# A change to a kernel

A Trainium2 kernel in raw Bass. Each change is traced through the code before it is run; then its result is given, and at the end why.

## The inputs

From the reference program:

~~~python
kernel_name = 'mk_xattn_seq_d2_seqx_r4_78b9ad'
~~~

The reference program's inputs, by name, type and shape:

~~~text
x: float32 [16, 128, 512]
ctx_2048: float32 [16, 128, 512]
L0_xattn_ln1_w: float32 [512]
L0_xattn_ln1_b: float32 [512]
L0_xattn_ln2_w: float32 [512]
L0_xattn_ln2_b: float32 [512]
L0_xattn_maa_x: float32 [512]
L0_xattn_maa_w1: float32 [512, 160]
L0_xattn_maa_w2: float32 [5, 32, 512]
L0_xattn_maa_stack: float32 [5, 512]
L0_xattn_time_decay: float32 [512]
L0_xattn_decay_w1: float32 [512, 64]
L0_xattn_decay_w2: float32 [64, 512]
L0_xattn_faaaa: float32 [32, 16]
L0_xattn_Wr: float32 [512, 512]
L0_xattn_Wk: float32 [512, 512]
L0_xattn_Wv: float32 [512, 512]
L0_xattn_Wg: float32 [512, 512]
L0_xattn_Wo: float32 [512, 512]
L0_xattn_gn_w: float32 [512]
L0_xattn_gn_b: float32 [512]
L0_xattn_ffn_maa_k: float32 [512]
L0_xattn_ffn_maa_r: float32 [512]
L0_xattn_ffn_Wk: float32 [512, 512]
L0_xattn_ffn_Wr: float32 [512, 512]
L0_xattn_ffn_Wv: float32 [512, 512]
L1_xattn_ln1_scale: float32 [512]
L1_xattn_ln1_offset: float32 [512]
L1_xattn_wq1: float32 [512, 2048]
L1_xattn_bq1: float32 [2048]
L1_xattn_wk1: float32 [512, 2048]
L1_xattn_bk1: float32 [2048]
L1_xattn_wv1: float32 [512, 2048]
L1_xattn_bv1: float32 [2048]
L1_xattn_wo1: float32 [2048, 512]
L1_xattn_bo1: float32 [512]
L1_xattn_bias_k1: float32 [1, 1, 16, 128]
L1_xattn_bias_v1: float32 [1, 1, 16, 128]
L1_xattn_ln2_scale: float32 [512]
L1_xattn_ln2_offset: float32 [512]
L1_xattn_wq2: float32 [512, 2048]
L1_xattn_bq2: float32 [2048]
L1_xattn_wk2: float32 [512, 2048]
L1_xattn_bk2: float32 [2048]
L1_xattn_wv2: float32 [512, 2048]
L1_xattn_bv2: float32 [2048]
L1_xattn_wo2: float32 [2048, 512]
L1_xattn_bo2: float32 [512]
L1_xattn_bias_k2: float32 [1, 1, 16, 128]
L1_xattn_bias_v2: float32 [1, 1, 16, 128]
L1_xattn_ln_mlp_scale: float32 [512]
L1_xattn_ln_mlp_offset: float32 [512]
L1_xattn_w_fc1: float32 [512, 2048]
L1_xattn_b_fc1: float32 [2048]
L1_xattn_w_fc2: float32 [2048, 512]
L1_xattn_b_fc2: float32 [512]
~~~

## The kernel

This version passes the check below. Parts that the changes do not touch are left out, as marked.

~~~python
import math
from contextlib import ExitStack
import numpy as np
import concourse.bass as bass
from concourse import mybir
ALU = mybir.AluOpType
ACT = mybir.ActivationFunctionType
AX = mybir.AxisListType.X
F32 = mybir.dt.float32
FR = mybir.dt.float32r
P = 128
B, L, E = 16, 128, 512
EC = E // P
NQ = B // 4
QT = 4 * L
HS = 16
EPS = 1e-5
NH, KD = 16, 128
F = 2048
SCALE = float(KD) ** -0.5
LORA = 32
# ... lines 22 to 24 left out
VEC = {n: i * EC for i, n in enumerate(VEC_NAMES)}
NV = len(VEC_NAMES) * EC
class Steps:
    def __init__(self, engine, sem, base=0):
        self.engine, self.sem, self.base, self.n = engine, sem, base, 0
    def link(self, instruction):
        self.n += 1
        instruction.then_inc(self.sem, 1)
        self.engine.wait_ge(self.sem, self.base + self.n)
# ... lines 34 to 43 left out
        ins = v.bn_aggr(mv[:, b, :], stats[:, b, :])
    ins.then_inc(stats_ready, 1)
def layernorm_dve(v, x4, xn4, stats, mv, std, rstd, bn_done, stats_ready, std_ready, xn0_ready, n, link):
    layernorm_stats(v, x4, stats, mv, rstd, bn_done, stats_ready, n)
    v.wait_ge(std_ready, n + 1)
    link(v.reciprocal(rstd[:, :], std[:, :]))
    for b in range(4):
        v.tensor_scalar(xn4[:, b, :], x4[:, b, :], mv[:, b, 0:1], rstd[:, b:b + 1], ALU.subtract,
                        ALU.mult).then_inc(xn0_ready, 1)
def time_mix(nc, io, x2, common):
    MIX = [None, 1, 2, 0, 3, 4]
    STEPS = 32
    with ExitStack() as ctx:
        def sb(n, s, d=F32):
            return ctx.enter_context(nc.sbuf_tensor("tm_" + n, s, d))
# ... lines 59 to 63 left out
        def ps(n, s):
            return ctx.enter_context(nc.psum_tensor("tm_" + n, s, F32))
        def sem(n):
            return ctx.enter_context(nc.semaphore("tm_" + n))
        vec, ident, eps, xq, xres, raw = [common[n] for n in ("vec", "ident", "eps", "xq", "xres", "raw")]
# ... lines 69 to 85 left out
        stats = sb("stats", [P, 4, 6])
        mv = sb("mv", [P, 4, 2])
        std = sb("std", [P, 4])
        rstd = sb("rstd", [P, 4])
# ... lines 90 to 112 left out
        first_in, const_in = sem("first_in"), sem("const_in")
        wv_in, wkr_in, spread_in, late_in = sem("wv_in"), sem("wkr_in"), sem("spread_in"), sem("late_in")
        w_hi_ready, w_ready = sem("w_hi_ready"), sem("w_ready")
        x_in = [sem("x_in%d" % b) for b in range(2)]
        s0_in, res_in, res_added = sem("s0_in"), sem("res_in"), sem("res_added")
        x2_out, cm_first_in = common["x2_out"], common["cm_first_in"]
        ready, pad_ready = sem("ready"), sem("pad_ready")
        ln_step, stats_ready, std_ready, xn0_ready = sem("ln_step"), sem("stats_ready"), sem("std_ready"), sem("xn0_ready")
        xnT_full, xn_ready, sx_ready = sem("xnT_full"), sem("xn_ready"), sem("sx_ready")
# ... lines 122 to 149 left out
        FIRST = (("vec", vec), ("ident", ident), ("prev1", prev), ("lora1", lora1), ("dec1", dec1))
        N_FIRST = 16 * len(FIRST)
# ... lines 152 to 156 left out
        def _(sp):
            def load_x(q, b):
                sp.dma_start(xq[:, b, :], io["x"][bass.ds(q * 4 + b, 1)].rearrange("a t e -> (a t) e")).then_inc(x_in[b // 3], 16)
            for b in range(4):
                load_x(0, b)
            for name, tile in FIRST:
                sp.dma_start(tile[:], io[name]).then_inc(first_in, 16)
            sp.dma_start(wv[:], io["l0w"][0]).then_inc(wv_in, 16)
            sp.dma_start(raw_lora2, io["lora2r"][:, 0:4, :]).then_inc(spread_in, 16)
            sp.dma_start(raw_lora2_last, io["lora2r"][:, 4:5, :]).then_inc(spread_in, 16)
            for name, tile in CONSTS:
                sp.dma_start(tile[:], io[name]).then_inc(const_in, 16)
            def store(q):
                sp.wait_ge(res_added, q * 4 + 4)
                sp.dma_start(x2[bass.ds(q * 4, 4)].rearrange("b t e -> t b e"), xres[:]).then_inc(x2_out, 16)
            def load_rows(q):
                sp.wait_ge(xn0_ready, q * 4)
# ... lines 174 to 185 left out
            for q in range(NQ):
                sp.wait_ge(x2_out, q * 16 + 16)
                sp.dma_start(xres[:], io["x"][bass.ds(q * 4, 4)].rearrange("b t e -> t b e")).then_inc(res_in, 16)
                if q < NQ - 2:
                    load_rows(q + 2)
                if q < NQ - 1:
# ... lines 192 to 198 stand in the diff
                sp.dma_start((wv, wk, wr)[w], io["l0w"][5 + w]).then_inc(cm_first_in, 16)
            store(NQ - 1)
        @block.gpsimd
        def _(gp):
            gp.memset(eps[:], EPS).then_inc(ready, 1)
# ... lines 204 to 209 left out
            def receptance_key(q, f):
# ... lines 211 to 218 left out
                gp.tensor_tensor(quad3(h5[:]), quad3(rr[:, f, :]), kk[:, f, :, 1:L + 1], ALU.mult).then_inc(rk_ready, 1)
            def value_lo(q, c):
                gp.wait_ge(v_hi_ready, q * 3 + c)
                gp.tensor_tensor(quad3(v_lo[:, c % 2, :]), vv[:, c, :, 0:L], quad3(v_hi[:, c % 2, :]), ALU.subtract).then_inc(v_split_ready, 1)
            def bonus(q, f):
# ... lines 224 to 226 left out
                gp.tensor_tensor(quad3(bb[:, f % 2, :]), quad3(ew[:]), vv[:, f, :, 1:L + 1], ALU.mult).then_inc(bonus_used, 1)
            def gate_mix(q, c):
                gp.wait_ge(xg_mixed, q * 4 + (c + 1))
                gp.tensor_tensor(xg[:, c, :], xg[:, c, :], sx[:, c, :], ALU.mult).then_inc(xg_ready, 1)
                gp.wait_ge(xg_ready, q * 8 + (2 * c + 1))
                gp.tensor_tensor(quad3(xg[:, c, :]), quad3(xg[:, c, :]), xn[:, c, :, 1:L + 1], ALU.add).then_inc(xg_ready, 1)
            def add_bonus(q, f):
                gp.wait_ge(att_ready, q * 4 + (f + 1))
                gp.wait_ge(bonus_used, q * 8 + (f * 2 + 2 if f < 3 else 6))
                gp.tensor_tensor(h5[:], h5[:], bb[:, f % 2, :], ALU.add).then_inc(bonus_used, 1)
            gp.wait_ge(w_ready, 1)
            gp.memset(wd[:], 0.0).then_inc(ready, 1)
            for q in range(NQ):
# ... lines 240 to 257 left out
                for t in range(STEPS):
# ... lines 259 to 262 left out
                    gp.tensor_tensor(prod[t % 4], state[t % 2], rr[:, g:g + 1, :].broadcast_to([P, 2, QT]), ALU.mult).then_inc(rs_ready, 1)
# ... lines 264 to 274 left out
        def _(act):
            def roots(q):
                act.wait_ge(stats_ready, q + 1)
                act.activation(std[:, :], mv[:, :, 1], ACT.Sqrt, bias=eps[:]).then_inc(std_ready, 1)
            def norm_apply(q, b):
                if b == 0:
                    act.wait_ge(ln_step, q * 6 + 6)
                act.activation(xa[:, b, :], xq[:, b, :], ACT.Identity, bias=shiftb[:, b:b + 1],
                               scale=rstd[:, b:b + 1]).then_inc(xn0_ready, 1)
            def normalised(q, c):
                act.wait_ge(xnT_full, q * 4 + (c + 1))
                act.activation(xn[:, c, :, 1:L + 1], quad3(xnT[c]), ACT.Identity,
                               bias=vec[:, VEC["ln1_b"] + c:VEC["ln1_b"] + c + 1],
# ... lines 288 to 319 left out
            def body(q, first, last=False):
# ... lines 321 to 357 left out
                def gate_mix(c):
# ... lines 359 to 362 left out
                    act.activation(xg[:, c, :], mx[1][:], ACT.Identity, bias=vec[:, s:s + 1]).then_inc(xg_mixed, 1)
# ... lines 364 to 372 left out
                if first:
                    act.wait_ge(const_in, N_CONST)
# ... lines 375 to 377 left out
                for t in range(STEPS):
# ... lines 379 to 383 left out
                    for f in range(EC):
# ... lines 385 to 401 left out
                        if not last and t == (20, 22, 24, 28)[f]:
                            norm_apply(q + 1, f)
                    if not last and t == 15:
                        roots(q + 1)
            def joint(q):
# ... lines 407 to 410 left out
                attended(q, 3)
                square(q, 3)
                deviation(q, 3)
# ... lines 414 to 419 stand in the diff
            roots(0)
            for b in range(4):
                norm_apply(0, b)
            act.wait_ge(first_in, N_FIRST)
# ... lines 424 to 428 left out
            with act.Fori(1, NQ - 1) as q:
                body(q, False)
                joint(q)
            body(NQ - 1, False, True)
            closing(NQ - 1)
        @block.vector
        def _(v):
            def norm_stats(q, b):
                if b == 0:
                    v.wait_ge(x_in[0], q * 48 + 48)
                elif b == 3:
                    v.wait_ge(x_in[1], q * 16 + 16)
                v.bn_stats(stats[:, b, :], xq[:, b, :]).then_inc(ln_step, 1)
            def norm_gather(q):
                v.wait_ge(ln_step, q * 6 + 4)
                v.memset(rstd[:, :], 1.0)
                for b in range(4):
                    ins = v.bn_aggr(mv[:, b, :], stats[:, b, :])
                ins.then_inc(stats_ready, 1)
            def norm_scale(q):
                v.wait_ge(std_ready, q + 1)
                v.reciprocal(rstd[:, :], std[:, :]).then_inc(ln_step, 1)
            def norm_shift(q):
                v.wait_ge(ln_step, q * 6 + 5)
                v.scalar_tensor_tensor(out=shiftb[:, :], in0=mv[:, :, 0], scalar=-1.0, in1=rstd[:, :],
                                       op0=ALU.mult, op1=ALU.mult).then_inc(ln_step, 1)
            def shift(q):
# ... lines 456 to 459 left out
                for c in range(EC):
                    v.wait_ge(xn_ready, q * 4 + (c + 1))
                    v.tensor_tensor(quad3(sx[:, c, :]), xn[:, c, :, 0:L], xn[:, c, :, 1:L + 1], ALU.subtract).then_inc(sx_ready, 1)
                    m = VEC["maa_x"] + c
                    v.wait_ge(sx_ready, q * 5 + (c + 2))
                    v.scalar_tensor_tensor(out=quad3(xf[:, c, :]), in0=quad3(sx[:, c, :]), scalar=vec[:, m:m + 1],
                                           in1=xn[:, c, :, 1:L + 1], op0=ALU.mult, op1=ALU.add).then_inc(xf_ready, 1)
            def mix(q, j, c, first=False):
# ... lines 468 to 472 left out
                v.scalar_tensor_tensor(out=mx[n % 2][:], in0=mx[n % 2][:], scalar=vec[:, s:s + 1],
                                       in1=sx[:, c, :], op0=ALU.add, op1=ALU.mult).then_inc(mx_scaled, 1)
                v.wait_ge(mx_scaled, q * 16 + own)
                tile = (xf, xv, xk, xr)[j - 1]
                v.tensor_tensor(quad3(tile[:, c, :]), quad3(mx[n % 2][:]), xn[:, c, :, 1:L + 1], ALU.add).then_inc(xf_ready, 1)
# ... lines 478 to 480 left out
            def hidden_lo(q):
                v.wait_ge(hl_hi, q * 2 + 1)
                v.tensor_tensor(h5_split[:, 1, :], h5[:], h5_split[:, 0, :], ALU.subtract).then_inc(hl_lo, 1)
# ... lines 484 to 489 left out
            def gated(q, f):
# ... lines 491 to 493 left out
                b_ = VEC["gn_b"] + f
                v.wait_ge(g_ready, q * 4 + (f + 1))
                v.wait_ge(y_ready, q * 8 + (2 * f + 1))
                v.scalar_tensor_tensor(out=vv[:, f, :, 1:L + 1], in0=quad3(gn[f][:]), scalar=vec[:, b_:b_ + 1],
                                       in1=quad3(gg[:, f, :]), op0=ALU.add, op1=ALU.mult).then_inc(y_ready, 1)
            def residual(q):
                v.wait_ge(res_in, q * 16 + 16)
                for b in range(4):
                    v.wait_ge(wo_full, q * 4 + (b + 1))
                    v.tensor_tensor(xres[:, b, :], xres[:, b, :], vb[:, b, :], ALU.add).then_inc(res_added, 1)
            def body(q, first, last=False):
# ... lines 505 to 513 left out
                for t in range(STEPS):
# ... lines 515 to 520 left out
                    v.tensor_tensor(pair4, pair4, kk[:, g:g + 1, :, 0:L].broadcast_to([P, 2, 4, L]), ALU.mult).then_inc(scanned, 1)
# ... lines 522 to 524 left out
                    for d in range(2):
                        v.tensor_tensor_scan(state[t % 2][:, d, :], wd[:, g].rearrange("p b t -> p (b t)"), pair[:, d, :], 0.0,
                                             ALU.mult, ALU.add).then_inc(scanned, 1)
# ... lines 528 to 536 left out
            def joint(q):
                more = q + 2 < NQ
                if more:
                    norm_stats(q + 2, 0)
                    norm_stats(q + 2, 1)
# ... lines 542 to 545 left out
                if more:
                    norm_stats(q + 2, 2)
                    norm_stats(q + 2, 3)
                    norm_gather(q + 2)
# ... lines 550 to 554 left out
                    mix(q + 1, 1, c)
                mixes(q + 1, 2)
                for c in range(EC):
# ... lines 558 to 565 stand in the diff
            v.memset(std[:], 1.0)
            for b in range(4):
                norm_stats(0, b)
            norm_gather(0)
            norm_scale(0)
            norm_shift(0)
            v.wait_ge(first_in, N_FIRST)
            shift(0)
            v.wait_ge(const_in, N_CONST)
            for f in range(EC):
                u = VEC["faaaa"] + f
                v.tensor_scalar(head_sum_u[:, f, :], head_sum[:], vec[:, u:u + 1], None, ALU.mult)
# ... lines 578 to 580 left out
            v.tensor_tensor(lora2p[32:64, 0:4, :], raw_lora2[32:64], lora2p[32:64, 0:4, :], ALU.subtract)
            v.tensor_tensor(lora2p[32:64, 4:5, :], raw_lora2_last[32:64], lora2p[32:64, 4:5, :], ALU.subtract).then_inc(w_ready, 1)
# ... lines 583 to 587 left out
            for q in range(1, NQ - 1):
# ... lines 589 to 593 left out
        def _(pe):
# ... lines 595 to 603 left out
            def transposes(q, c):
                pe.wait_ge(xn0_ready, q * 4 + 4)
                for b in range(4):
                    ins = pe.transpose(xnT[c][:, b * P:(b + 1) * P], xa[:, b, c * P:(c + 1) * P], ident[:])
                ins.then_inc(xnT_full, 1)
            def lora(q, k, c):
                pe.wait_ge(xf_ready, q * 20 + (c + 1))
                rows = (P, LORA)[k]
# ... lines 612 to 885 left out
            pe.wait_ge(first_in, N_FIRST)
# ... lines 887 to 894 left out
def channel_mix(nc, io, x2, x3, common, early):
    with ExitStack() as ctx:
        def sb(n, s, d=F32):
            return ctx.enter_context(nc.sbuf_tensor("cm_" + n, s, d))
        def ps(n, s):
            return ctx.enter_context(nc.psum_tensor("cm_" + n, s, F32))
        def sem(n):
            return ctx.enter_context(nc.semaphore("cm_" + n))
        vec, ident, eps, prev, xq, xres = [common[n] for n in ("vec", "ident", "eps", "prev0", "xq", "xres")]
        gate, relu, gy = [common["raw"][:, j * EC:(j + 1) * EC, :] for j in range(3)]
# ... lines 905 to 907 left out
        stats = sb("stats", [P, 4, 6])
        mv = sb("mv", [P, 4, 2])
        std = sb("std", [P, 4])
        rstd = sb("rstd", [P, 4])
        lnx = sb("lnx", [P, 4, E])
# ... lines 913 to 916 left out
        x_lo = [sb("xk_lo", [P, EC, QT], FR), sb("xr_lo", [P, EC, QT], FR)]
        k2_hi = sb("k2_hi", [P, EC, QT], FR)
        k2_lo = sb("k2_lo", [P, EC, QT], FR)
# ... lines 920 to 926 stand in the diff
        ln_step, xnT_full, xn_ready, prev_ready = sem("ln_step"), sem("xnT_full"), sem("xn_ready"), sem("prev_ready")
        sx_ready, xf_ready, hi_ready, split_ready = sem("sx_ready"), sem("xf_ready"), sem("hi_ready"), sem("split_ready")
# ... lines 929 to 933 left out
        @block.sync
        def _(sp):
# ... lines 936 to 946 stand in the diff
                    sp.dma_start(early["sv"][:], io["wv"][0]).then_inc(early["wv_in"], 16)
                    sp.dma_start(early["hv"][:], io["head_vec"]).then_inc(early["const_in"], 16)
# ... lines 949 to 955 stand in the diff
        def _(gp):
            gp.memset(rest[:], 0.0).then_inc(x3_out, 16)
        @block.scalar
        def _(act):
            def split_w(j):
                act.wait_ge(first_in, N_FIRST)
                act.activation(w_hi[:, j], raw[j][:], ACT.Copy).then_inc(w_hi_ready, 1)
            def roots(q):
                act.wait_ge(stats_ready, q + 1)
                act.activation(std[:, :], mv[:, :, 1], ACT.Sqrt, bias=eps[:]).then_inc(std_ready, 1)
            def normalised(q):
                act.wait_ge(xnT_full, q + 1)
                for c in range(EC):
                    act.activation(xn[:, c, :, 1:L + 1], tr[:, c, :].rearrange("p (b t) -> p b t", b=4), ACT.Identity,
                                   bias=vec[:, VEC["ln2_b"] + c:VEC["ln2_b"] + c + 1],
                                   scale=vec[:, VEC["ln2_w"] + c:VEC["ln2_w"] + c + 1]).then_inc(xn_ready, 1)
# ... lines 972 to 982 left out
            def gates(q):
                for b in range(4):
# ... lines 985 to 991 stand in the diff
            mix_hi(0, 1)
# ... lines 993 to 999 stand in the diff
                mix_hi(q + 1, 0)
# ... lines 1001 to 1006 stand in the diff
                v.wait_ge(w_hi_ready, j + 1)
                v.tensor_tensor(w_lo[:, j], raw[j][:], w_hi[:, j], ALU.subtract).then_inc(w_ready, 1)
            def link(q):
                def step(ins):
# ... lines 1011 to 1022 stand in the diff
                for c in range(EC):
                    v.wait_ge(xn_ready, q * 4 + (c + 1))
                    v.tensor_tensor(sx[:, c, :].rearrange("p (b t) -> p b t", b=4), xn[:, c, :, 0:L],
                                    xn[:, c, :, 1:L + 1], ALU.subtract).then_inc(sx_ready, 1)
            def mix(q, j, name):
                for c in range(EC):
                    v.wait_ge(sx_ready, q * 4 + (c + 1))
                    m = VEC[name] + c
                    v.scalar_tensor_tensor(out=xf[j][:, c, :].rearrange("p (b t) -> p b t", b=4),
                                           in0=sx[:, c, :].rearrange("p (b t) -> p b t", b=4), scalar=vec[:, m:m + 1],
                                           in1=xn[:, c, :, 1:L + 1], op0=ALU.mult, op1=ALU.add).then_inc(xf_ready, 1)
                for c in range(EC):
                    v.wait_ge(hi_ready, q * 8 + (4 * j + c + 1))
                    v.tensor_tensor(x_lo[j][:, c, :], xf[j][:, c, :], x_hi[j][:, c, :], ALU.subtract).then_inc(split_ready, 1)
            def first_mix():
                v.tensor_copy(xn[:, :, :, 0], prev[:, :, 0:4]).then_inc(prev_ready, 1)
                v.wait_ge(prev_ready, 1)
                for c in range(EC + 1):
                    if c < EC:
                        v.wait_ge(xn_ready, c + 1)
                        v.tensor_tensor(sx[:, c, :].rearrange("p (b t) -> p b t", b=4), xn[:, c, :, 0:L],
                                        xn[:, c, :, 1:L + 1], ALU.subtract).then_inc(sx_ready, 1)
                        v.wait_ge(sx_ready, c + 1)
                        m = VEC["ffn_maa_k"] + c
                        v.scalar_tensor_tensor(out=xf[0][:, c, :].rearrange("p (b t) -> p b t", b=4),
                                               in0=sx[:, c, :].rearrange("p (b t) -> p b t", b=4), scalar=vec[:, m:m + 1],
                                               in1=xn[:, c, :, 1:L + 1], op0=ALU.mult, op1=ALU.add).then_inc(xf_ready, 1)
                    if c > 0:
                        v.wait_ge(hi_ready, c)
                        v.tensor_tensor(x_lo[0][:, c - 1, :], xf[0][:, c - 1, :], x_hi[0][:, c - 1, :], ALU.subtract).then_inc(split_ready, 1)
            def square(q):
                for c in range(EC):
                    v.wait_ge(relu_ready, q * 4 + (c + 1))
                    v.tensor_tensor(xf[0][:, c, :], relu[:, c, :], relu[:, c, :], ALU.mult).then_inc(k2_ready, 1)
                for c in range(EC):
                    v.wait_ge(k2_hi_ready, q * 4 + (c + 1))
                    v.tensor_tensor(k2_lo[:, c, :], xf[0][:, c, :], k2_hi[:, c, :], ALU.subtract).then_inc(k2_split_ready, 1)
            def add(q):
                v.wait_ge(res_in, q * 16 + 16)
                for b in range(4):
                    v.wait_ge(gate_ready, q * 4 + (b + 1))
                    v.wait_ge(y_full, q * 4 + (b + 1))
                    v.tensor_tensor(gy[:, b, :], gate[:, b, :], mm[:, b, :], ALU.mult).then_inc(gated, 1)
# ... lines 1066 to 1072 stand in the diff
            mix(0, 1, "ffn_maa_r")
# ... lines 1074 to 1080 stand in the diff
                mix(q + 1, 0, "ffn_maa_k")
# ... lines 1082 to 1095 stand in the diff
                    if read is not None:
                        pe.wait_ge(gated, read + (f + 1))
                    for c in range(EC):
# ... lines 1099 to 1102 left out
            def receptances(q):
                for b in range(4):
                    for c in range(EC):
                        pe.wait_ge(split_ready, q * 8 + (4 + c + 1))
                        ins = mm3(pe, tr[:, b, :], (x_hi[1][:, c, b * P:(b + 1) * P], x_lo[1][:, c, b * P:(b + 1) * P]),
                                  (w_hi[:, 1, c, :], w_lo[:, 1, c, :]), c == 0, c == EC - 1)
                    ins.then_inc(r_full, 1)
            def values(q):
                for b in range(4):
                    for c in range(EC):
                        pe.wait_ge(k2_split_ready, q * 4 + (c + 1 if b == 0 else 4))
# ... lines 1114 to 1120 stand in the diff
                pe.wait_ge(split_ready, c + 1)
                for f in range(EC):
                    ins = mm3(pe, mm[:, f, :], (w_hi[:, 0, c, f * P:(f + 1) * P], w_lo[:, 0, c, f * P:(f + 1) * P]),
                              (x_hi[0][:, c, :], x_lo[0][:, c, :]), c == 0, c == EC - 1)
                    if c == EC - 1:
                        ins.then_inc(k_full, 1)
            with pe.Fori(0, NQ - 1) as q:
# ... lines 1128 to 1134 stand in the diff
            receptances(NQ - 1)
            values(NQ - 1)
def cross_attend(nc, io, x3, out, common, early):
    HT = 8
    G = NH // 2
    KW = L + 1
# ... lines 1141 to 1147 stand in the diff
        def sb(n, s, d=F32):
            return ctx.enter_context(nc.sbuf_tensor("ca_" + n, s, d))
        def two(n, s):
            return (sb(n + "_hi", s, FR), sb(n + "_lo", s, FR))
        def sem(n):
            return ctx.enter_context(nc.semaphore("ca_" + n))
        vec, ident, eps = common["vec"], common["ident"], common["eps"]
        hv, sk, sv, bvr = early["hv"], early["sk"], early["sv"], early["bvr"]
# ... lines 1156 to 1158 left out
        xres = [common["raw"][:, 0:HT, :], early["ctx"]]
        lt = common["raw"][:, HT:HT + 4, :]
        stats = sb("stats", [P, 4, 6])
        mv = sb("mv", [P, 4, 2])
        std = sb("std", [P, 4])
        rstd = sb("rstd", [P, 4])
# ... lines 1165 to 1169 left out
        qT = [common["xres"][:, i, :] for i in range(2)]
        kT = [sb("k%d" % i, [P, 4, KW]) for i in range(2)]
        vT = [common["xq"][:, 2 * i:2 * i + 2, :].rearrange("p a (b m) -> p (a b) m", b=2) for i in range(2)]
        pr = [sb("pr%d" % i, [P, 4, KW]) for i in range(2)]
        pT = [common["xres"][:, 2 + i, :] for i in range(2)]
# ... lines 1175 to 1183 left out
        ps = ctx.enter_context(nc.psum_tensor("ca_ps", [P, 8, QT], F32))
        const_in, dv_in, wk_in, wv_in, c_in = [early[n] for n in ("const_in", "dv_in", "wk_in", "wv_in", "c_in")]
        x3_out = common["x3_out"]
        bo_in, dv_ready = sem("bo_in"), sem("dv_ready")
        x_in = [sem("x_in%d" % quad) for quad in range(2)]
        out_done = sem("out_done")
        c_hi, c_split = sem("c_hi"), sem("c_split")
# ... lines 1191 to 1197 stand in the diff
        q_full, k_full, v_full, o_full = sem("q_full"), sem("k_full"), sem("v_full"), sem("o_full")
        q_out, k_out, v_out, o_out, kcol = sem("q_out"), sem("k_out"), sem("v_out"), sem("o_out"), sem("kcol")
        sc_full, mx_done, max_done, exp_done = sem("sc_full"), sem("mx_done"), sem("max_done"), sem("exp_done")
# ... lines 1201 to 1206 left out
        class Unit:
            def __init__(self, h, st, g, quad):
                self.h, self.st, self.g, self.quad = h, st, g, quad
                self.n = g * 2 + ((h * 2 + st) * 16 + quad)
                self.wq = g + (h * 24 + st * 8)
                self.wkv = g + (h * 16 + st * 8)
                self.o = g * 2 + (h * 48 + st * 16 + quad)
                self.ln = (h * 3 + st) * 2 + quad
                self.last = isinstance(g, int) and (h, st, g, quad) == (1, 1, G - 1, 1)
# ... lines 1216 to 1256 left out
        def _(sp):
# ... lines 1258 to 1280 left out
            sp.wait_ge(x3_out, NQ * 16 + 16)
# ... lines 1282 to 1285 left out
            for h in range(2):
                for i in range(16):
# ... lines 1288 to 1295 left out
                    if more:
                        sp.wait_ge(wv_split, kv + 1)
                        sp.dma_start(sv[:], io["wv"][(kv + 1) % 16]).then_inc(wv_in, 16)
                        sp.wait_ge(dv_ready, kv + 1)
                        sp.dma_start(bvr[:], io["bvb"][(kv + 1) % 16]).then_inc(dv_in, 16)
# ... lines 1301 to 1303 left out
                    sp.dma_start(sk[:], io["wk"][(kv + 1) % 16]).then_inc(wk_in, 16)
# ... lines 1305 to 1325 left out
        def _(gp):
            def value_bias(i):
                gp.wait_ge(dv_in, 16 * (i + 1))
                if i > 0:
                    gp.wait_ge(v_out, i * 4)
# ... lines 1331 to 1336 stand in the diff
            value_bias(0)
            gp.wait_ge(bo_in, 16)
            for h in range(2):
# ... lines 1340 to 1350 left out
        def _(act):
# ... lines 1352 to 1357 left out
            def query_out(C, hd, bank):
                act.wait_ge(q_full, C.n * 2 + (hd + 1))
                wait_apart(act)
                act.activation(qT[hd][:], ps[:, bank, :], ACT.Identity, bias=head_col(C, "bq", hd)).then_inc(q_out, 1)
            def key_out(C, hd):
                act.wait_ge(k_full, C.n * 2 + (hd + 1))
                wait_apart(act)
                act.activation(kT[hd][:, :, 0:L].rearrange("p b (j s) -> p b s j", s=TB), ps[:, BANK_K, :].rearrange("p (b s j) -> p b s j", b=4, j=4), ACT.Identity,
                               bias=head_col(C, "bk", hd)).then_inc(k_out, 1)
            def exps(A, hd):
                act.wait_ge(max_done, A.n * 2 + (hd + 1))
                for b in range(4):
                    o = (b % 2) * KW
                    ins = act.activation(pr[hd][:, b, :], ps[:, BANK_SC + b // 2, o:o + KW], ACT.Exp,
                                         bias=nbs[hd][:, b:b + 1], scale=SCALE, accum_out=sms[hd][:, b:b + 1])
                ins.then_inc(exp_done, 1)
            def context_hi(A, hd):
                act.wait_ge(pv_full, A.n * 2 + (hd + 1))
# ... lines 1376 to 1388 stand in the diff
                        act.wait_ge(lh_dve, ln * 2 + (c + 1))
                    else:
                        act.wait_ge(lh_act, ln * 2 + (c - 1))
                    act.activation(h2[0][:, c, quad * QT:(quad + 1) * QT], lt[:, c, :], ACT.Copy).then_inc(h_hi, 1)
# ... lines 1393 to 1396 left out
            def first():
                C = Unit(0, 0, 0, 0)
                split_one(wk, sk, wk_in, wk_hi, 0)
                act.wait_ge(c_in[0], 16)
# ... lines 1401 to 1414 stand in the diff
                exps(A, 0)
                key_out(C, 0)
                split_one(wo, so, wo_in, wo_hi, C.wq)
                exps(A, 1)
                key_out(C, 1)
                roots(C.ln)
                split_one(wk, sk, wk_in, wk_hi, C.wkv + 1)
                context_hi(A, 0)
                context_hi(A, 1)
                norm_hi(C.ln, C.st, 1)
# ... lines 1425 to 1428 left out
            def slot(A, C):
                exps(A, 0)
                query_out(C, 0, BANK_Q)
                if C.quad == 0:
                    split_one(wv, sv, wv_in, wv_hi, C.wkv)
# ... lines 1434 to 1475 left out
            def gelus(M, k):
# ... lines 1477 to 1480 left out
                act.activation(gelu[:, k, :], ps[:, M.banks[k], :], ACT.Gelu,
                               bias=hv[:, bass.ds(M.g * 2 + (10 * NH + k), 1)]).then_inc(gelu_ready, 1)
# ... lines 1483 to 1514 left out
        def _(v):
            def split_q(i, k):
                v.wait_ge(wq_hi, i * 2 + (k + 1))
                v.tensor_tensor(wq[1][:, :, k * P:(k + 1) * P], sq[:, :, k * P:(k + 1) * P], wq[0][:, :, k * P:(k + 1) * P],
                                ALU.subtract).then_inc(wq_split, 1)
            def split_one(w, raw, w_hi, w_split, i):
                v.wait_ge(w_hi, i + 1)
                v.tensor_tensor(w[1][:], raw[:], w[0][:], ALU.subtract).then_inc(w_split, 1)
            def value_out(C, i):
                v.wait_ge(v_full, C.n * 2 + (i + 1))
                v.wait_ge(dv_ready, C.wkv + 1)
                v.tensor_tensor(vT[C.quad][:, 2 * i:2 * i + 2, :], ps[:, BANK_O + i, :].rearrange("p (b m) -> p b m", b=2),
                                dv[:].rearrange("p (a m) -> p a m", a=1).broadcast_to([P, 2, 256]), ALU.subtract).then_inc(v_out, 1)
            def key_col(C, hd):
                v.wait_ge(k_full, C.n * 2 + (hd + 1))
                col = (C.st * 5 + HV["bias_k"]) * NH + hd
                v.tensor_scalar(kT[hd][:, :, L:KW], hv[:, bass.ds(C.g * 2 + col, 1)].rearrange("p (a b) -> p a b", b=1).broadcast_to([P, 4, 1]),
                                1.0, None, ALU.mult).then_inc(kcol, 1)
            def row_max(A, hd):
                v.wait_ge(sc_full, A.n * 2 + (hd + 1))
                sc = ps[:, BANK_SC:BANK_SC + 2, 0:2 * KW].rearrange("p a (b k) -> p a b k", b=2)
                v.tensor_reduce(mxs[hd][:].rearrange("p (a b) -> p a b", a=2), sc, AX, ALU.max).then_inc(mx_done, 1)
                v.wait_ge(mx_done, A.n * 2 + (hd + 1))
                v.tensor_scalar(nbs[hd][:], mxs[hd][:], -SCALE, None, ALU.mult).then_inc(max_done, 1)
            def normalise(A, hd):
# ... lines 1540 to 1542 left out
                v.tensor_tensor(pr[hd][:, :, 0:L], pr[hd][:, :, 0:L],
                                rss[hd][:].rearrange("p (a b) -> p a b", b=1).broadcast_to([P, 4, L]), ALU.mult).then_inc(norm_done, 1)
# ... lines 1545 to 1547 left out
            def context_lo(A, hd):
                v.wait_ge(ct_hi, A.n * 2 + (hd + 1))
                v.scalar_tensor_tensor(out=cT[hd][1][:], in0=ps[:, CTX_BANKS[hd], :], scalar=head_col(A, "bias_v", hd),
                                       in1=cT[hd][0][:], op0=ALU.add, op1=ALU.subtract).then_inc(ct_split, 1)
            def add_output(U, b):
                v.wait_ge(bo_added, U.ln + 1)
                v.wait_ge(o_full, U.o * 4 + (b + 1))
                v.tensor_tensor(xres[U.h][:, U.quad * 4 + b, :], xres[U.h][:, U.quad * 4 + b, :], ps[:, BANK_O + b % 2, :],
                                ALU.add).then_inc(o_out, 1)
            def batch_stats(h, quad, batches):
# ... lines 1558 to 1564 stand in the diff
                ins.then_inc(stats_ready, 1)
            def norm_stats(ln, h, quad):
# ... lines 1567 to 1575 stand in the diff
                    v.tensor_scalar(lt[:, b, :], xres[h][:, quad * 4 + b, :], mv[:, b, 0:1], rstd[:, b:b + 1], ALU.subtract,
                                    ALU.mult).then_inc(xn0_ready, 1)
            def norm_lo(ln, st, quad, U, added=0):
# ... lines 1579 to 1585 stand in the diff
                    v.wait_ge(h_hi, ln * 4 + (c + 1))
                    v.tensor_tensor(h2[1][:, c, quad * QT:(quad + 1) * QT], lt[:, c, :], h2[0][:, c, quad * QT:(quad + 1) * QT],
                                    ALU.subtract).then_inc(h_split, 1)
            def ctx_lo(n):
                v.wait_ge(c_hi, n + 4)
                quad = n % 2
                v.tensor_tensor(c2[1][:, :, quad * QT:(quad + 1) * QT], xres[1][:, quad * 4:quad * 4 + 4, :],
                                c2[0][:, :, quad * QT:(quad + 1) * QT], ALU.subtract).then_inc(c_split, 1)
            def first():
                C = Unit(0, 0, 0, 0)
                split_one(wk, sk, wk_hi, wk_split, 0)
                for c in range(EC):
# ... lines 1598 to 1615 stand in the diff
                if C.h == 1 and C.st == 0:
                    v.wait_ge(x_in[1], 32)
                if C.st == 1:
# ... lines 1619 to 1626 left out
                norm_apply(C.ln, C.h, 1)
# ... lines 1628 to 1632 left out
                norm_lo(C.ln, C.st, 1, A)
# ... lines 1634 to 1766 left out
        def _(pe):
# ... lines 1768 to 1815 left out
            def outputs(U, lhs, w, values=None, batches=range(4)):
                pe.wait_ge(wo_split, w + 1)
                for b in batches:
                    if values is not None and b < 2:
                        pe.wait_ge(v_out, values + (b - 1))
                    if b > 0 or not (isinstance(U.g, int) and U.o == 0):
                        pe.wait_ge(o_out, U.o * 4 + (b - 1))
                    for k in range(2):
                        if values is not None and b == 0:
                            pe.wait_ge(ct_split, U.n * 2 + (k + 1))
                        ins = mm3(pe, ps[:, BANK_O + b % 2, :], [t[:, b * L:(b + 1) * L] for t in lhs[k]],
# ... lines 1827 to 1830 left out
            def norm_transpose(ln, queries, keys):
                pe.wait_ge(q_out, queries)
                pe.wait_ge(k_out, keys)
                for b in range(4):
                    pe.wait_ge(xn0_ready, ln * 4 + (b + 1))
                    for c in range(EC):
                        ins = pe.transpose(ps[:, LN_BANKS[c], b * P:(b + 1) * P], lt[:, b, c * P:(c + 1) * P], ident[:])
# ... lines 1838 to 1843 stand in the diff
                key(C, 1)
# ... lines 1845 to 1851 stand in the diff
            def passing(A, C):
                scores(A, 0)
                pe.wait_ge(q_out, C.n * 2)
# ... lines 1855 to 1862 left out
                norm_transpose(C.ln, C.n * 2, C.n * 2 + 2)
# ... lines 1864 to 1866 left out
            def second(A, C):
                if C.h == 1 and C.st == 0:
# ... lines 1869 to 1933 left out
            def mlp_last(B, C):
                if C is not None:
                    pe.wait_ge(gelu_ready, B.m * 2 + 2)
                    norm_transpose(C.ln, C.n * 2, C.n * 2 + 2)
# ... lines 1938 to 1941 left out
            whole(pe, first, second, slot, turn, mlp_turn, mlp_second, mlp_slot, mlp_last)
def build(nc, io, out):
    x2 = nc.dram_tensor("x2_dram", (B, L, E), F32, kind="Internal").ap()
    x3 = nc.dram_tensor("x3_dram", (B, L, E), F32, kind="Internal").ap()
    with ExitStack() as whole:
        def sb(n, s, d=F32):
            return whole.enter_context(nc.sbuf_tensor(n, s, d))
        def sem(n):
            return whole.enter_context(nc.semaphore(n))
        common = {"vec": sb("vec", [P, NV]), "ident": sb("ident", [P, P]), "eps": sb("eps", [P, 1]),
                  "prev0": sb("prev0", [P, EC, B]), "xq": sb("xq", [P, 4, E]), "xres": sb("xres", [P, 4, E]),
                  "raw": sb("raw", [P, 3 * EC, E]), "cm_first_in": sem("cm_first_in"),
                  "x2_out": sem("x2_out"), "x3_out": sem("x3_out")}
        time_mix(nc, io, x2, common)
# ... lines 1956 to 1962 stand in the diff
    return np.ascontiguousarray(a.reshape(-1, EC, P).transpose(2, 0, 1).reshape(P, -1))
def w_tiles(w, m):
    k, n = w.shape
    return np.ascontiguousarray(w.reshape(k // P, P, n // m, m).transpose(2, 1, 0, 3))
def layouts(i):
# ... lines 1968 to 1976 left out
    a["vec"] = vec_table(np.stack(vecs))
    a["ident"] = np.eye(P, dtype=np.float32)
# ... lines 1979 to 2028 left out
~~~

## The check

Each version is built for the chip and then run in the instruction-level simulator with its race detector on. The run must end, and the outputs must be finite and agree with the reference within bounds. A version can fail by a data race, a semaphore race, a deadlock, NaN or inf, wrong values, a read of memory that it has not written, or a refusal by the build. The simulator fills memory that was never written with NaN and refuses most reads of bytes that still belong to an earlier tile. The race detector takes semaphore waits and drains, with what follows from them, as order. Queue order serves between TensorE's matmuls and transposes, except in the row-tile case below; on another engine it does not order a compute instruction's write after an earlier compute instruction's read, whatever the distance. It also counts as data races, when nothing orders them, two engines on one PSUM bank and 32-partition quadrant, reads included; two matmuls from different row tiles of one tiling mode into one bank and quadrant; and two Pool instructions in which different Q7 cores both read or both write the same 16 partitions, the cores being counted from each operand's start partition. A wait on an engine's compute instruction covers its earlier compute instructions. Most reads of SBUF or PSUM bytes last written under another tensor's name are refused, padding included.

## Change 1, to the kernel above

~~~diff
--- before.py
+++ after.py
@@ -192,7 +192,7 @@
                     load_states(q + 1)
                     store(q)
             sp.wait_ge(xn0_ready, NQ * 4)
-            sp.dma_start(xq[:], x2[0:4].rearrange("b t e -> t b e")).then_inc(cm_first_in, 16)
+            sp.dma_start(xq[:], x2[0:4].rearrange("b t e -> t b e")).then_inc(x_in[0], 16)
             sp.dma_start(common["prev0"][:], io["prev0"]).then_inc(cm_first_in, 16)
             for w, (full, count) in enumerate(((v_full, NQ * 4), (k_full, NQ * 4), (r_full, NQ * 4))):
                 sp.wait_ge(full, count)
@@ -414,6 +414,7 @@
                 front(q + 1, False)
             def closing(q):
                 attended(q, 3)
+                roots(NQ)
                 square(q, 3)
                 deviation(q, 3)
             act.wait_ge(ready, 1)
@@ -558,8 +559,19 @@
                     if c == 3:
                         residual(q)
                     mix(q + 1, 3, c)
+            def next_rows():
+                v.wait_ge(x_in[0], NQ * 48 + 16)
+                for b in range(4):
+                    v.bn_stats(stats[:, b, :], xq[:, b, :]).then_inc(ln_step, 1)
+                norm_gather(NQ)
+                norm_scale(NQ)
+                v.wait_ge(ln_step, NQ * 6 + 5)
+                for b in range(4):
+                    v.tensor_scalar(xq[:, b, :], xq[:, b, :], mv[:, b, 0:1], rstd[:, b:b + 1], ALU.subtract,
+                                    ALU.mult).then_inc(cm_first_in, 1)
             def closing(q):
                 gated(q, 2)
+                next_rows()
                 inverse(q, 3)
                 gated(q, 3)
                 residual(q)
@@ -920,7 +932,7 @@
         tr = ps("tr", [P, 4, QT])
         mm = ps("mm", [P, 4, QT])
         first_in, x2_out, x3_out = common["cm_first_in"], common["x2_out"], common["x3_out"]
-        N_FIRST = 16 * 5
+        N_FIRST = 16 * 4 + 4
         w_hi_ready, w_ready = sem("w_hi_ready"), sem("w_ready")
         x_in, res_in, added = sem("x_in"), sem("res_in"), sem("added")
         bn_done, stats_ready, std_ready, xn0_ready = sem("bn_done"), sem("stats_ready"), sem("std_ready"), sem("xn0_ready")
@@ -936,11 +948,16 @@
             sp.wait_ge(x2_out, NQ * 16 + 16)
             def load_and_store(q, more):
                 if more:
-                    sp.wait_ge(xn0_ready, q * 4 + 4)
+                    if isinstance(q, int):
+                        sp.wait_ge(xnT_full, 1)
+                    else:
+                        sp.wait_ge(xn0_ready, q * 4)
                     sp.dma_start(xq[:], x2[bass.ds(q * 4 + 4, 4)].rearrange("b t e -> t b e")).then_inc(x_in, 16)
                 sp.wait_ge(x3_out, q * 16 + 16)
                 sp.dma_start(xres[:], x2[bass.ds(q * 4, 4)].rearrange("b t e -> t b e")).then_inc(res_in, 16)
                 if not more:
+                    sp.wait_ge(xn0_ready, q * 4)
+                    sp.dma_start(xq[:], x3[0:4].rearrange("b t e -> t b e")).then_inc(x_in, 16)
                     sp.dma_start(early["ctx"][:, 0:4, :], io["ctxT"][:, :, 0:QT]).then_inc(early["c_in"][0], 16)
                     sp.dma_start(early["ctx"][:, 4:8, :], io["ctxT"][:, :, QT:2 * QT]).then_inc(early["c_in"][1], 16)
                     sp.dma_start(early["sk"][:], io["wk"][0]).then_inc(early["wk_in"], 16)
@@ -949,7 +966,8 @@
                     sp.dma_start(early["bvr"][:], io["bvb"][0]).then_inc(early["dv_in"], 16)
                 sp.wait_ge(added, q * 4 + 4)
                 sp.dma_start(x3[bass.ds(q * 4, 4)].rearrange("b t e -> t b e"), xres[:]).then_inc(x3_out, 16)
-            with sp.Fori(0, NQ - 1) as q:
+            load_and_store(0, True)
+            with sp.Fori(1, NQ - 1) as q:
                 load_and_store(q, True)
             load_and_store(NQ - 1, False)
         @block.gpsimd
@@ -985,7 +1003,6 @@
                     act.wait_ge(r_full, q * 4 + (b + 1))
                     act.activation(gate[:, b, :], tr[:, b, :], ACT.Sigmoid).then_inc(gate_ready, 1)
             split_w(0)
-            roots(0)
             normalised(0)
             mix_hi(0, 0)
             split_w(1)
@@ -993,7 +1010,7 @@
             split_w(2)
             act.wait_ge(w_ready, 3)
             with act.Fori(0, NQ - 1) as q:
-                roots(q + 1)
+                roots(q)
                 square(q)
                 gates(q)
                 normalised(q + 1)
@@ -1001,6 +1018,7 @@
                 mix_hi(q + 1, 1)
             square(NQ - 1)
             gates(NQ - 1)
+            roots(NQ - 1)
         @block.vector
         def _(v):
             def split_w(j):
@@ -1011,12 +1029,12 @@
                     ins.then_inc(ln_step, 1)
                     v.wait_ge(ln_step, q + 1)
                 return step
-            def norm(q, first=False):
-                if first:
-                    v.wait_ge(first_in, N_FIRST)
-                else:
-                    v.wait_ge(x_in, q * 16)
+            def norm(q):
+                v.wait_ge(x_in, q * 16 + 16)
                 layernorm_dve(v, xq, lnx, stats, mv, std, rstd, bn_done, stats_ready, std_ready, xn0_ready, q, link(q))
+            def next_rows():
+                v.wait_ge(x_in, NQ * 16)
+                layernorm_dve(v, xq, xq, stats, mv, std, rstd, bn_done, stats_ready, std_ready, early["xn0_ready"], NQ - 1, link(NQ - 1))
             def shift(q):
                 v.tensor_copy(xn[:, :, :, 0], prev[:, :, bass.ds(q * 4, 4)]).then_inc(prev_ready, 1)
                 v.wait_ge(prev_ready, q + 1)
@@ -1066,7 +1084,7 @@
                     v.wait_ge(gated, q * 4 + (b + 1))
                     v.tensor_tensor(xres[:, b, :], xres[:, b, :], gy[:, b, :], ALU.add).then_inc(added, 1)
             v.memset(std[:], 1.0)
-            norm(0, True)
+            v.wait_ge(first_in, N_FIRST)
             split_w(0)
             first_mix()
             split_w(1)
@@ -1074,7 +1092,7 @@
             split_w(2)
             with v.Fori(0, NQ - 1) as q:
                 v.wait_ge(xnT_full, q + 1)
-                norm(q + 1)
+                norm(q)
                 square(q)
                 shift(q + 1)
                 v.wait_ge(k2_split_ready, q * 4 + 4)
@@ -1082,14 +1100,15 @@
                 add(q)
                 mix(q + 1, 1, "ffn_maa_r")
             square(NQ - 1)
+            next_rows()
             add(NQ - 1)
         @block.tensor
         def _(pe):
-            def transpose(q):
-                for b in range(4):
-                    pe.wait_ge(xn0_ready, q * 4 + (b + 1))
+            def transpose(rows, ready, done):
+                for b in range(4):
+                    pe.wait_ge(ready, done + (b + 1))
                     for c in range(EC):
-                        ins = pe.transpose(tr[:, c, b * P:(b + 1) * P], lnx[:, b, c * P:(c + 1) * P], ident[:])
+                        ins = pe.transpose(tr[:, c, b * P:(b + 1) * P], rows[:, b, c * P:(c + 1) * P], ident[:])
                 ins.then_inc(xnT_full, 1)
             def keys(q, read=None):
                 for f in range(EC):
@@ -1114,7 +1133,7 @@
                         ins = mm3(pe, mm[:, b, :], (k2_hi[:, c, b * P:(b + 1) * P], k2_lo[:, c, b * P:(b + 1) * P]),
                                   (w_hi[:, 2, c, :], w_lo[:, 2, c, :]), c == 0, c == EC - 1)
                     ins.then_inc(y_full, 1)
-            transpose(0)
+            transpose(xq, first_in, N_FIRST - 4)
             pe.wait_ge(xn_ready, 4)
             pe.wait_ge(w_ready, 1)
             for c in range(EC):
@@ -1128,7 +1147,7 @@
                 pe.wait_ge(w_ready, 2)
                 receptances(q)
                 pe.wait_ge(gate_ready, q * 4 + 4)
-                transpose(q + 1)
+                transpose(lnx, xn0_ready, q * 4)
                 pe.wait_ge(w_ready, 3)
                 values(q)
                 keys(q + 1, q * 4)
@@ -1141,7 +1160,7 @@
     BANK_Q, BANK_K, BANK_O, BANK_SC = 0, 1, 2, 5
     CTX_BANKS = (7, 4)
     TB = 32
-    LN_BANKS = (0, 1, 5, 6)
+    LN_BANKS, FIRST_BANKS = (0, 1, 5, 6), (0, 4, 5, 6)
     FC_BANKS = ((4, 7), (5, 6))
     HV = {"bq": 0, "bk": 1, "bias_k": 3, "bias_v": 4}
     with ExitStack() as ctx:
@@ -1191,7 +1210,7 @@
         wq_in, wo_in = sem("wq_in"), sem("wo_in")
         wq_hi, wk_hi, wv_hi, wo_hi = sem("wq_hi"), sem("wk_hi"), sem("wv_hi"), sem("wo_hi")
         wq_split, wk_split, wv_split, wo_split = sem("wq_split"), sem("wk_split"), sem("wv_split"), sem("wo_split")
-        bn_done, stats_ready, std_ready, xn0_ready = sem("bn_done"), sem("stats_ready"), sem("std_ready"), sem("xn0_ready")
+        bn_done, stats_ready, std_ready, xn0_ready = sem("bn_done"), sem("stats_ready"), sem("std_ready"), early["xn0_ready"]
         rstd_done, lnT_full, lh_dve, lh_act, h_hi, h_split = (sem("rstd_done"), sem("lnT_full"), sem("lh_dve"), sem("lh_act"),
                                                               sem("h_hi"), sem("h_split"))
         bo_added = sem("bo_added")
@@ -1331,6 +1350,8 @@
                 gp.tensor_tensor(dv[:], bvr[:, 0, :], bvr[:, 1, :], ALU.subtract).then_inc(dv_ready, 1)
             def add_bo(h, st, quad):
                 gp.wait_ge(xn0_ready, ((h * 3 + st) * 2 + quad) * 4 + 4)
+                if h == 0 and st == 0 and quad == 0:
+                    gp.wait_ge(x_in[0], 16)
                 for b in range(quad * 4, quad * 4 + 4):
                     ins = gp.tensor_tensor(xres[h][:, b, :], xres[h][:, b, :], bo[:, st, :], ALU.add)
                 ins.then_inc(bo_added, 1)
@@ -1376,13 +1397,13 @@
                 wait_apart(act)
                 act.activation(cT[hd][0][:], ps[:, CTX_BANKS[hd], :], ACT.Identity, bias=head_col(A, "bias_v", hd)).then_inc(ct_hi, 1)
             def roots(ln):
-                act.wait_ge(stats_ready, ln + 1)
+                act.wait_ge(stats_ready, ln)
                 act.activation(std[:, :], mv[:, :, 1], ACT.Sqrt, bias=eps[:]).then_inc(std_ready, 1)
             def norm_hi(ln, st, quad):
                 act.wait_ge(lnT_full, ln + 1)
                 for c in (2, 3):
                     w, b_ = VEC["s%d" % (st + 1)] + c, VEC["o%d" % (st + 1)] + c
-                    act.activation(lt[:, c, :], ps[:, LN_BANKS[c], :], ACT.Identity, bias=vec[:, b_:b_ + 1],
+                    act.activation(lt[:, c, :], ps[:, (LN_BANKS if ln else FIRST_BANKS)[c], :], ACT.Identity, bias=vec[:, b_:b_ + 1],
                                    scale=vec[:, w:w + 1]).then_inc(lh_act, 1)
                 for c in range(EC):
                     if c < 2:
@@ -1401,14 +1422,13 @@
                 for c in range(EC):
                     act.activation(c2[0][:, c, 0:QT], xres[1][:, c, :], ACT.Copy).then_inc(c_hi, 1)
                 split_one(wv, sv, wv_in, wv_hi, 0)
+                norm_hi(0, 0, 0)
                 act.wait_ge(const_in, 16)
                 key_out(C, 0)
-                roots(0)
                 key_out(C, 1)
                 split_q(0, 0)
                 split_q(0, 1)
                 ctx_hi(1)
-                norm_hi(0, 0, 0)
                 query_out(C, 0, BANK_Q)
                 query_out(C, 1, BANK_K)
             def second(A, C):
@@ -1558,7 +1578,7 @@
                 for b in batches:
                     v.bn_stats(stats[:, b, :], xres[h][:, quad * 4 + b, :]).then_inc(bn_done, 1)
             def joined_stats(ln):
-                v.wait_ge(bn_done, ln * 4 + 4)
+                v.wait_ge(bn_done, ln * 4)
                 v.memset(rstd[:, :], 1.0)
                 for b in range(4):
                     ins = v.bn_aggr(mv[:, b, :], stats[:, b, :])
@@ -1567,9 +1587,9 @@
                 batch_stats(h, quad, range(4))
                 joined_stats(ln)
             def norm_apply(ln, h, quad):
-                v.wait_ge(std_ready, ln + 1)
+                v.wait_ge(std_ready, ln)
                 v.reciprocal(rstd[:, :], std[:, :]).then_inc(rstd_done, 1)
-                v.wait_ge(rstd_done, ln + 1)
+                v.wait_ge(rstd_done, ln)
                 if ln > 0:
                     v.wait_ge(h_split, ln * 4)
                 for b in range(4):
@@ -1579,7 +1599,7 @@
                 v.wait_ge(lnT_full, ln + 1)
                 for c in (0, 1):
                     w, b_ = VEC["s%d" % (st + 1)] + c, VEC["o%d" % (st + 1)] + c
-                    v.tensor_scalar(lt[:, c, :], ps[:, LN_BANKS[c], :], vec[:, w:w + 1], vec[:, b_:b_ + 1], ALU.mult, ALU.add).then_inc(lh_dve, 1)
+                    v.tensor_scalar(lt[:, c, :], ps[:, (LN_BANKS if ln else FIRST_BANKS)[c], :], vec[:, w:w + 1], vec[:, b_:b_ + 1], ALU.mult, ALU.add).then_inc(lh_dve, 1)
                 for c in range(EC):
                     if U is not None and c >= added:
                         add_output(U, c)
@@ -1598,18 +1618,15 @@
                     v.wait_ge(c_hi, c + 1)
                     v.tensor_tensor(c2[1][:, c, 0:QT], xres[1][:, c, :], c2[0][:, c, 0:QT], ALU.subtract).then_inc(c_split, 1)
                 split_one(wv, sv, wv_hi, wv_split, 0)
-                v.wait_ge(x_in[0], 16)
-                norm_stats(0, 0, 0)
+                norm_lo(0, 0, 0, None)
                 v.wait_ge(const_in, 16)
                 key_col(C, 0)
-                norm_apply(0, 0, 0)
                 key_col(C, 1)
                 split_q(0, 0)
                 split_q(0, 1)
                 ctx_lo(1)
                 value_out(C, 0)
                 value_out(C, 1)
-                norm_lo(0, 0, 0, None)
                 v.wait_ge(x_in[1], 16)
             def second(A, C):
                 row_max(A, 0)
@@ -1838,6 +1855,11 @@
                 ins.then_inc(lnT_full, 1)
             def first():
                 C = Unit(0, 0, 0, 0)
+                pe.wait_ge(xn0_ready, 4)
+                for b in range(4):
+                    for c in range(EC):
+                        ins = pe.transpose(ps[:, FIRST_BANKS[c], b * P:(b + 1) * P], common["xq"][:, b, c * P:(c + 1) * P], ident[:])
+                ins.then_inc(lnT_full, 1)
                 for c in range(EC):
                     pe.wait_ge(c_split, c + 1)
                     key(C, 0, (c,))
@@ -1845,7 +1867,6 @@
                 value(C, 0, 0)
                 value(C, 1, 0)
                 pe.wait_ge(const_in, 16)
-                norm_transpose(0, 0, 2)
                 query(C, 0, BANK_Q)
                 query(C, 1, BANK_K)
                 pe.wait_ge(c_split, 5)
@@ -1956,7 +1977,8 @@
         early = {"hv": sb("ca_hv", [P, 11 * NH]), "ctx": sb("ca_xres1", [P, 8, E]), "sk": sb("ca_sk", [P, EC, 256]),
                  "sv": sb("ca_sv", [P, EC, 256]), "bvr": sb("ca_bvr", [P, 2, 256]),
                  "c_in": [sem("c_in%d" % quad) for quad in range(2)],
-                 "wk_in": sem("wk_in"), "wv_in": sem("wv_in"), "dv_in": sem("dv_in"), "const_in": sem("const_in")}
+                 "wk_in": sem("wk_in"), "wv_in": sem("wv_in"), "dv_in": sem("dv_in"), "const_in": sem("const_in"),
+                 "xn0_ready": sem("ca_xn0_ready")}
         channel_mix(nc, io, x2, x3, common, early)
         cross_attend(nc, io, x3, out, common, early)
 def vec_table(a):
~~~

### Trace

1. Hunks in order.
- SP in time_mix: the x2[0:4] load into `xq` now increments `x_in[0]`, not `cm_first_in`.
- ACT closing: adds `roots(NQ)`. DVE closing: adds `next_rows` (stats, mv, std, rstd, `xq` in place, four `cm_first_in` increments).
- channel_mix: N_FIRST 80→68. SP peels trip 0, shifts the WAR waits, and prefetches x3[0:4] into `xq`. ACT roots, DVE norm and the PE transpose source are shifted one quad; DVE `next_rows` increments `early["xn0_ready"]`.
- cross_attend: FIRST_BANKS (0,4,5,6), shared xn0_ready, an x_in wait on Pool, ln counts lowered by one, first() reordered on ACT, DVE and PE, one new semaphore in build.

2. time_mix load. `x_in[0]` receives 3·16 per quad, so 192 after four quads; the new load makes 208, and `NQ * 48 + 16` is 208. Before the load, SP waits xn0_ready 16, so ACT has finished reading `xq`, `shiftb` and `rstd` for quad 3. In SP's q=3 trip x2_out ≥ 64 puts store(0) well before the x2 read. Both agree.

3. time_mix `next_rows`. `ln_step` stands at 24. Four bn_stats make 28, which `norm_gather(NQ)` waits for. `stats_ready` becomes 5 and `roots(NQ)` waits 5; std_ready 5 is what `norm_scale(NQ)` waits for; the reciprocal gives 29, and the line waits `NQ * 6 + 5` = 29. Could the memset of `rstd` race with ACT's scale read? x_in 208 follows SP's xn0_ready wait, so it is ordered. Could the memset and the reciprocal race on one engine? stats_ready, sitting on a later bn_aggr, passes through ACT back to std_ready and covers the memset. The in-place write to `xq` follows the ln_step wait covering bn_stats.

4. Deadlock there? ACT runs attended(3), roots(NQ), square(3), deviation(3). DVE runs gated(2), next_rows, inverse(3). In the passing order attended(3) preceded the deviation that inverse(3) consumes, so it cannot need inverse(3) or anything after it. SP's x2 load needs only xn0_ready 16 and earlier stores. No cycle.

5. `cm_first_in` total: prev0 and three weight loads give 64, DVE gives 4, so 68 = N_FIRST. PE waits 65..68. Can a partial mix meet 65? With DMA increments of 16, three loads plus four is 52, so 65 needs all four loads and at least one DVE increment. Even if the engines' +1 increments are counted singly, DMA never exceeds 64, so 64+k proves k DVE increments, and those are ordered among themselves. The transpose reads only `xq` rows and `ident`. The remaining question is whether the detector dislikes the mixed sources; `x3_out` already mixes a Pool increment with DMAs, though with amounts of 16. The Trainium skill's DMA page advises a dedicated semaphore, so this stays a small risk.

6. channel_mix SP. Trip 0: `xnT_full` ≥ 1 means PE has read `xq`; load x2[4:8], x_in 16. Trip 1: xn0_ready 4 (norm(0) done), x_in 32. Trip 2: xn0_ready 8, x_in 48. Trip 3: x3_out ≥ 64 (Pool's 16 plus three stores), so x3[0:4] is in DRAM; xn0_ready 12; x_in 64. DVE norm(q) waits 16, 32, 48 and next_rows waits 64. All match.

7. channel_mix norm chain. norm(0) uses n=0: ln_step 1, stats_ready 1, ACT `roots(0)`, xn0_ready 4; PE `transpose(lnx, xn0_ready, 0)` waits 1..4. The `lnx` WAR: norm(1) waits xnT_full 2, given by that transpose. `rstd` and `mv` WAR on DVE: the same wait follows PE's xn0_ready wait. For next_rows, x_in 64 follows SP's xn0_ready 12. n=3 gives bn_done 16, stats_ready 4, ln_step 4, and ACT's last `roots(NQ - 1)` waits 4. The body of layernorm_stats is left out in part; the in-place writes follow the std_ready wait and the linked reciprocal, which cover the bn_stats reads of `xq`.

8. Tail deadlock? DVE: square(3), next_rows, add(3). ACT: square(3), gates(3), roots(3). gates(3) waits r_full from PE receptances(3), fed by mix(3,1), which is done in the loop. SP's wait for `added` 16 comes after the x3 load is issued. No cycle.

9. cross_attend counts. ln=0 no longer increments bn_done, stats_ready, std_ready or rstd_done; waits become ln·4 and ln, so ln=1 waits 4, 1, 1, 1. xn0_ready begins at 4 from channel_mix, so ln·4+(b+1) still fits. `ln` is a Python number because `xres[h]` and `"s%d"` index with its parts, so `if ln` is legal.

10. Removed `norm_transpose(0, 0, 2)` carried `pe.wait_ge(k_out, 2)`, which kept `query(C, 1, BANK_K)` behind ACT's read of bank 1. Is that order lost? The query multiplies wq; DVE `split_q` waits wq_hi, and ACT's split_q(0,·) follows key_out(C, 1). A wait on an engine's compute instruction covers its earlier compute instructions, so the wq_split wait that the split weights require carries the order.

11. FIRST_BANKS avoid bank 1, used by key, and banks 2 and 3, used by value. Bank 0 is next written by query(C, 0), after h_split, which follows DVE's read. Banks 5 and 6 are read by ACT, whose h_hi precedes h_split; bank 4 is read by DVE.

12. first() order. PE transposes first on xn0_ready 4 and raises lnT_full 1. DVE: wk split, contexts, wv split, norm_lo. ACT: the same order, then norm_hi. norm_lo gives lh_dve 1, 2, ACT gives h_hi 1..4, DVE gives h_split. Neither waits for key_out, so key(C, 1) on PE cannot close a cycle. `vec` was loaded in time_mix, hence moving before const_in is sound.

13. `lt` is raw[8:12], formerly `gy`, read in add(3) after the early xn0_ready increments. Can ACT write it too early? Early ready alone would not order it, but ACT already writes new-scope tiles such as ca wk_hi into freed channel_mix space on a DMA wait alone, which relies on the block boundary joining engines. The same boundary covers PE's first PSUM transposes in both stages.

14. `vT[0]` overlays `xq[:, 0:2]`. value_out(C, 0) follows norm_lo, which waits lnT_full 1, after PE's reads; the tensor name is the same. Pool's add_bo(0,0,0) now waits x_in[0] 16 itself, and add_output follows bo_added.

15. Weighing: no fault found. The riskiest new accesses are bank 1 in query(C, 1), closed by the ACT order before split_q, and `xq` overwritten by vT, closed by `v.wait_ge(lnT_full, ln + 1)`. Doubt remains over mixed increments on cm_first_in and the omitted lines. The forecast is a pass.

Verdict before the run: it passes the check (chance of passing: 82 in 100).

### Result

The version failed with a semaphore race.

~~~text
SemaphoreRace: PE (I-5269) waits for semaphore $100 cm_first_in >= 65, which can be met part-way through SP (I-115) (incremented it to 16), SP (I-117) (incremented it to 32), SP (I-119) (incremented it to 48), SP (I-121) (incremented it to 64): on hardware the wait may pass before all of it has landed.
~~~

## Trying a fix

PE's wait for `cm_first_in >= 65` is the first of the four in `transpose(xq, first_in, N_FIRST - 4)`. The message's 16, 32, 48 and 64 are SP's four loads: `prev0` and three weights. Each DMA adds its 16 in parts from several engines, and DVE's `next_rows` adds four ones to the same count. A total such as 61 from the loads plus 4 from DVE already meets 65, with a load unfinished. Step 5 argued that 65 still proves one DVE increment, but the check also refuses a threshold that unfinished DMAs can fill. The change made this mix with `then_inc(cm_first_in, 1)` and `16 * 4 + 4`. The rows need their own semaphore, counted 1 to 4; the loads keep a full total of 64. Holding PE until 68 would only add an unneeded dependence on the weights.

~~~diff
--- before.py
+++ after.py
@@ -569,5 +569,5 @@
                 for b in range(4):
                     v.tensor_scalar(xq[:, b, :], xq[:, b, :], mv[:, b, 0:1], rstd[:, b:b + 1], ALU.subtract,
-                                    ALU.mult).then_inc(cm_first_in, 1)
+                                    ALU.mult).then_inc(common["cm_rows_ready"], 1)
             def closing(q):
                 gated(q, 2)
@@ -933,5 +933,5 @@
         mm = ps("mm", [P, 4, QT])
         first_in, x2_out, x3_out = common["cm_first_in"], common["x2_out"], common["x3_out"]
-        N_FIRST = 16 * 4 + 4
+        N_FIRST = 16 * 4
         w_hi_ready, w_ready = sem("w_hi_ready"), sem("w_ready")
         x_in, res_in, added = sem("x_in"), sem("res_in"), sem("added")
@@ -1134,5 +1134,5 @@
                                   (w_hi[:, 2, c, :], w_lo[:, 2, c, :]), c == 0, c == EC - 1)
                     ins.then_inc(y_full, 1)
-            transpose(xq, first_in, N_FIRST - 4)
+            transpose(xq, common["cm_rows_ready"], 0)
             pe.wait_ge(xn_ready, 4)
             pe.wait_ge(w_ready, 1)
@@ -1973,5 +1973,5 @@
                   "prev0": sb("prev0", [P, EC, B]), "xq": sb("xq", [P, 4, E]), "xres": sb("xres", [P, 4, E]),
                   "raw": sb("raw", [P, 3 * EC, E]), "cm_first_in": sem("cm_first_in"),
-                  "x2_out": sem("x2_out"), "x3_out": sem("x3_out")}
+                  "x2_out": sem("x2_out"), "x3_out": sem("x3_out"), "cm_rows_ready": sem("cm_rows_ready")}
         time_mix(nc, io, x2, common)
         early = {"hv": sb("ca_hv", [P, 11 * NH]), "ctx": sb("ca_xres1", [P, 8, E]), "sk": sb("ca_sk", [P, EC, 256]),
~~~

PE now waits 1 to 4 on a count that only DVE raises, and each step proves one row block of `xq`. ACT and DVE wait for 64, the whole of the four loads. PE's transposes need only `xq` and `ident`; its matmuls follow `w_ready`, so weights stay ordered. The added cost is one semaphore. The larger risk is a second fault in the `FIRST_BANKS` or early-prefetch parts, which the first report may have hidden. Chance of passing: 79 in 100.

The patched version passed the check.

The run confirms that the separate semaphore ends the report and that no second fault stops the simulated check; the patched version was not run on a chip. The patch cures the fault: PE counts 1 to 4 on DVE's increments alone, and `first_in` waits ask for the loads' full 64. It keeps the row-by-row transposes and gives up one semaphore. No other printed place needs mending. `FIRST_BANKS` and the prefetch passed only together with the rest, so neither is proven alone.

## Why change 1 failed

The deciding rule comes from the message: a wait must not be one that can be met while DMAs it may count are still part-way. The Trainium skill's DMA page agrees: participating engines add their units separately, and an intermediate value does not tell which bytes have landed.

The printed code suggests that the checker alone objects. DMA never gives more than 64, so 64+b+1 proves b+1 in-order DVE increments. Transpose b reads only that `xq` row and `ident`, loaded under another semaphore. In the failing version the wait for 68 comes before PE goes on to the weights. No chip run shows this.

The kernel before the change waited for the full 80 on the printed `first_in` waits, and transposed after `xn0_ready`, which only DVE increments.

The trace in hindsight. Step 5 went wrong. "three loads plus four is 52, so 65 needs all four loads" treats each DMA as one lump of 16, although the units land singly. The next sentence allows single increments but asks only whether k DVE increments are proved. That part is right, and it is why the data appear safe, but it leaves open whether the wait can pass part-way through the DMAs, which the check treats as a semaphore race.

The printed `N_FIRST = 16 * 4 + 4` beside `pe.wait_ge(ready, done + (b + 1))` showed three waits below the total of a semaphore mixing DMA and engine increments. The comparison with `x3_out` did not help: its printed waits fall on multiples of 16.

Step 15 kept the doubt but not the finding. Step 13 rests on an order at the block boundary that it asserted without a quoted line; the passing run of the patched version raised no objection there in the simulator.

To carry over. When engine increments of 1 are added to a semaphore that DMAs also raise, check each wait below the full total by letting every engine increment arrive first, except one ordered after the wait or after all the increments that it counts, and seeing whether fewer than all units of the DMAs that it counts then satisfy it. Judge separately whether the data read are proved ready.
